# A change to a kernel

A Trainium2 kernel in Tile. Each change is traced through the code before it is run; then its result is given, and at the end why.

## The inputs

From the reference program:

~~~python
kernel_name = 'mk_seq_postln_d1_jaxref_r2_810fc7'
_drawn_inputs = setup_inputs
def setup_inputs(seed: int=0):
    np.random.seed(seed)
    _w = jnp.asarray
    def _L0_attn_setup():
        import jax, jax.numpy as jnp
        import numpy as np
        NUM_HEADS = 16
        key = jax.random.key(seed)
        kx, kq, kk, kv = jax.random.split(key, 4)
        N, S, D = (2, 2048, 512)
        scale = 1.0 / np.sqrt(D)
        x = jax.random.normal(kx, (N, S, D), dtype=jnp.float32)
        Wq = jax.random.normal(kq, (D, D), dtype=jnp.float32) * scale
        Wk = jax.random.normal(kk, (D, D), dtype=jnp.float32) * scale
        Wv = jax.random.normal(kv, (D, D), dtype=jnp.float32) * scale
        return {'x': x, 'Wq': Wq, 'Wk': Wk, 'Wv': Wv}
    _L0_attn_in = _L0_attn_setup()
    def _L0_ffn_setup():
        import jax, jax.numpy as jnp
        import numpy as np
        MAX_VAL = 100.0
        key = jax.random.key(seed)
        k1, k2, k3 = jax.random.split(key, 3)
        B, S, D_IN, D_OUT = (4, 4096, 512, 512)
        x = jax.random.normal(k1, (B, S, D_IN), dtype=jnp.float32)
        weights = jax.random.normal(k2, (D_OUT, D_IN), dtype=jnp.float32)
        scale = jnp.ones((D_OUT,), dtype=jnp.float32)
        bias = jax.random.normal(k3, (D_OUT,), dtype=jnp.float32)
        return {'x': x, 'weights': weights, 'scale': scale, 'bias': bias}
    _L0_ffn_in = _L0_ffn_setup()
    _d = {'L0_attn_x': _L0_attn_in['x'], 'L0_attn_Wq': _L0_attn_in['Wq'], 'L0_attn_Wk': _L0_attn_in['Wk'], 'L0_attn_Wv': _L0_attn_in['Wv'], 'L0_ffn_weights': _L0_ffn_in['weights'], 'L0_ffn_scale': _L0_ffn_in['scale'], 'L0_ffn_bias': _L0_ffn_in['bias']}
    _x0 = _d['L0_attn_x']
    _d['L0_attn_x'] = jax.random.normal(jax.random.fold_in(jax.random.key(seed), 1), (4, 2048, 512), dtype=_x0.dtype)
    del _x0
    return _d
def setup_inputs(seed=0):
    import zlib
    import numpy as np
    out = dict(_drawn_inputs(seed))
    spreads = {'L0_ffn_scale': (1.0, 0.2)}
    factors = {}
    for name, (base, spread) in spreads.items():
        noise = np.random.default_rng([zlib.crc32(name.encode()), seed]).standard_normal(out[name].shape)
        drawn = base * np.exp(spread * noise) if base else spread * noise
        out[name] = jnp.asarray(drawn.astype(out[name].dtype))
    for name, factor in factors.items():
        out[name] = (out[name] * factor).astype(out[name].dtype)
    return out
~~~

## The kernel

This version passes the check below.

~~~python
import math
from collections import defaultdict
from contextlib import ExitStack
import concourse.bass as bass
import concourse.tile as tile
from concourse import mybir
from concourse.bass import ds, ts
from concourse.masks import make_identity
from concourse._compat import with_exitstack
F32 = mybir.dt.float32
BF16 = mybir.dt.bfloat16
AF = mybir.ActivationFunctionType
ALU = mybir.AluOpType
AX = mybir.AxisListType
PSUM = bass.MemoryType.PSUM
@with_exitstack
def kernel_body(
    ctx: ExitStack,
    tc: tile.TileContext,
    x: bass.AP,
    wq: bass.AP,
    wk: bass.AP,
    wv: bass.AP,
    w_ffn: bass.AP,
    ffn_scale: bass.AP,
    ffn_bias: bass.AP,
    out: bass.AP,
):
    nc = tc.nc
    B, S, D = x.shape
    P = 128
    H = 16
    HD = D // H
    HG = 4
    NG = H // HG
    DC = D // P
    QB = 512
    NQB = S // QB
    NTQ = QB // P
    NT = S // P
    NKB = S // QB
    EPS = 1e-5
    MAX_VAL = 100.0
    SM_SCALE = 1.0 / math.sqrt(HD)
    STEPS = NQB * NT
    THIRDS = (0, 172, 344, D)
    LEAD = NT + 6
    ctx.enter_context(tc.manual_schedule())
    const = ctx.enter_context(tc.tile_pool(name="const", bufs=1))
    xpool = ctx.enter_context(tc.tile_pool(name="xpool", bufs=2))
    stage = ctx.enter_context(tc.tile_pool(name="stage", bufs=4))
    mpool = ctx.enter_context(tc.tile_pool(name="mpool", bufs=2))
    cpool = ctx.enter_context(tc.tile_pool(name="cpool", bufs=2))
    dram = ctx.enter_context(tc.tile_pool(name="dram", bufs=1, space=bass.MemoryType.DRAM))
    xtpool = ctx.enter_context(tc.tile_pool(name="xtpool", bufs=NQB))
    kpool = ctx.enter_context(tc.tile_pool(name="kpool", bufs=2))
    qpool = ctx.enter_context(tc.tile_pool(name="qpool", bufs=3))
    vpool = ctx.enter_context(tc.tile_pool(name="vpool", bufs=2))
    ppool = ctx.enter_context(tc.tile_pool(name="ppool", bufs=4))
    apool = ctx.enter_context(tc.tile_pool(name="apool", bufs=2))
    work = ctx.enter_context(tc.tile_pool(name="work", bufs=2))
    once = ctx.enter_context(tc.tile_pool(name="once", bufs=1))
    small = ctx.enter_context(tc.tile_pool(name="small", bufs=2))
    psum = ctx.enter_context(tc.tile_pool(name="psum", bufs=1, space=PSUM))
    ps = psum.tile([P, 8, QB], F32, name="ps")
    clock = {"PE": 0.0, "ACT": 0.0, "DVE": 0.0}
    free_at = [0.0] * 8
    form = [None]
    def take(engine="PE"):
        i = min(range(8), key=lambda k: free_at[k])
        clock[engine] = max(clock[engine], free_at[i])
        free_at[i] = math.inf
        return i
    def runs(shape, us):
        clock["PE"] += us + (0.1 if form[0] != shape else 0.0)
        form[0] = shape
    def spend(engine, us, ready=0.0):
        clock[engine] = max(clock[engine], ready) + us
        return clock[engine]
    def give(i, engine, us):
        free_at[i] = spend(engine, us, clock["PE"] + 0.2) + 0.1
    def cols_of(i, a, b):
        return ps[:, i, : a * b].rearrange("p (a b) -> p a b", a=a)
    ident = const.tile([P, P], F32, name="ident")
    make_identity(nc, ident)
    ident_bf = const.tile([P, P], BF16, name="ident_bf")
    nc.vector.tensor_copy(ident_bf, ident)
    ones_bf = const.tile([P, P], BF16, name="ones_bf")
    nc.vector.memset(ones_bf, 1.0)
    ones = const.tile([P, HD], F32, name="ones")
    nc.vector.memset(ones, 1.0)
    power = const.tile([P, NTQ], F32, name="power")
    nc.vector.memset(power, -0.5)
    eps_t = const.tile([P, 1], F32, name="eps_t")
    nc.vector.memset(eps_t, EPS)
    split = [const.tile([P, NTQ, HG, HD], BF16, name=f"split{i}") for i in range(2)]
    for t in split:
        nc.gpsimd.memset(t, 0.0)
    def load_weight(w, name):
        if name == "ws":
            raw = xpool.tile([P, DC, D], F32, tag="xg", name="raw_ws")
        else:
            raw = ppool.tile([P, DC, D], F32, tag="p", name=f"raw_{name}")
        nc.scalar.dma_start(out=raw, in_=w.rearrange("(c p) i -> p c i", p=P))
        return raw
    wT = {}
    def transpose_weight(name, ic):
        if ic == 0:
            wT[name] = const.tile([P, DC, D], F32, name=f"{name}T")
        i = take()
        pt = cols_of(i, DC, P)
        for oc in range(DC):
            nc.tensor.transpose(pt[:, oc, :], raws[name][:, oc, ts(ic, P)], ident)
        runs("full", 0.44)
        nc.scalar.copy(wT[name][:, ic, :].rearrange("p (c o) -> p c o", c=DC), pt)
        give(i, "ACT", 0.6)
    def sign_weights():
        ws = raws["ws"]
        nc.gpsimd.tensor_scalar(ws, ws, 0.0, 2.0, ALU.is_ge, ALU.mult)
        for oc in range(DC):
            nc.gpsimd.tensor_scalar(
                ws[:, oc, :], ws[:, oc, :], 1.0, scale_t[:, oc : oc + 1], ALU.subtract, ALU.mult
            )
    raws = {n: load_weight(w, n) for n, w in (("wk", wk), ("wq", wq))}
    scale_t = const.tile([P, DC], F32, name="scale_t")
    bias_bc = const.tile([P, D], F32, name="bias_bc")
    def load_rest():
        for n, w in (("wv", wv), ("ws", w_ffn)):
            raws[n] = load_weight(w, n)
        nc.sync.dma_start(out=scale_t, in_=ffn_scale.rearrange("(c p) -> p c", p=P))
        nc.sync.dma_start(out=bias_bc, in_=ffn_bias.partition_broadcast(P))
    xT = {}
    xin = {}
    res = {}
    xg = {}
    xc = {}
    kT = {}
    qT = {}
    vv = {}
    negm = {}
    parts = {}
    acc = {}
    last_p = {}
    outs = {}
    rec = {}
    coming = [(b, g, j) for b in range(B) for g in range(NQB) for j in range(NTQ)]
    def load_x():
        if coming:
            b, g, j = coming.pop(0)
            xin[b, g, j] = stage.tile([P, D], F32, tag="xs", name="xs")
            nc.sync.dma_start(out=xin[b, g, j], in_=x[b, ds(g * QB + j * P, P), :])
    def transpose_x(b, g, j):
        if j == 0:
            xT[b, g] = xtpool.tile([P, DC, QB], F32, tag="xT", name=f"xT_{b}_{g}")
        xs = xin.pop((b, g, j))
        i = take()
        pt = cols_of(i, DC, P)
        for c in range(DC):
            nc.tensor.transpose(pt[:, c, :], xs[:, ts(c, P)], ident)
        runs("full", 0.44)
        nc.scalar.copy(xT[b, g][:, :, ts(j, P)], pt)
        give(i, "ACT", 0.6)
        load_x()
    def piece(lhs, rhs, dst):
        i = take()
        pp = ps[:, i, :P]
        for c in range(DC):
            nc.tensor.matmul(
                pp, lhsT=lhs(c), rhs=rhs(c), start=(c == 0), stop=(c == DC - 1)
            )
        runs("full", 0.89)
        nc.scalar.copy(dst, pp)
        give(i, "ACT", 0.27)
    def tokens(n, t):
        return lambda c: xT[n // NG, t // NTQ][:, c, ts(t % NTQ, P)]
    def weights(name, n):
        return lambda c: wT[name][:, c, ts(n % NG, P)]
    def project_k(n, t):
        if n not in kT:
            kT[n] = kpool.tile([P, S], F32, tag="kT", name="kT")
        piece(weights("wk", n), tokens(n, t), kT[n][:, ts(t, P)])
    def project_q(n, t):
        qb, j = divmod(t, NTQ)
        if (n, qb) not in qT:
            qT[n, qb] = qpool.tile([P, QB], F32, tag="qT", name="qT")
        piece(weights("wq", n), tokens(n, t), qT[n, qb][:, ts(j, P)])
    def project_v(n, t):
        if n not in vv:
            vv[n] = vpool.tile([P, NT, P], F32, tag="vv", name="vv")
        piece(tokens(n, t), weights("wv", n), vv[n][:, t, :])
    def max_unit(n, qb, u, first):
        qc, kb = divmod(u, NKB)
        if u == 0:
            parts[n, qb] = small.tile([P, NTQ, HG, NKB], F32, tag="part", name="part")
        part = parts[n, qb]
        if n == qb == 0:
            kb, qc = divmod(u, NTQ)
        banks = [take() for _ in range(HG)]
        for h in range(HG):
            rows = slice(h * HD, (h + 1) * HD)
            nc.tensor.matmul(
                ps[:, banks[h], :], lhsT=qT[n, qb][rows, ts(qc, P)],
                rhs=kT[n][rows, ts(kb, QB)], start=True, stop=True,
            )
        runs("rows", 0.86)
        first()
        def row_max(h, src):
            nc.vector.tensor_reduce(
                part[:, qc, h : h + 1, kb], src, AX.X, ALU.max, negate=True
            )
        for h in range(HG - 1):
            row_max(h, ps[:, banks[h], :])
            give(banks[h], "DVE", 0.6)
        moved = mpool.tile([P, QB], F32, tag="moved", name="moved")
        nc.scalar.copy(moved, ps[:, banks[-1], :])
        give(banks[-1], "ACT", 0.6)
        def later():
            row_max(HG - 1, moved)
            spend("DVE", 0.6, clock["ACT"])
        return later
    def max_parts(n, qb):
        part = parts.pop((n, qb))
        i = take("DVE")
        nm = cols_of(i, NTQ, HG)
        sp = split[qb % 2]
        nc.vector.tensor_reduce(nm, part, AX.X, ALU.min)
        nc.vector.tensor_copy(sp[:, :, :, 0], nm)
        nc.vector.tensor_tensor(nm, nm, sp[:, :, :, 0], ALU.subtract)
        nc.vector.tensor_copy(sp[:, :, :, 1], nm)
        nc.vector.tensor_tensor(sp[:, :, :, 2], nm, sp[:, :, :, 1], ALU.subtract)
        free_at[i] = spend("DVE", 1.25)
    def max_rows(n, qb):
        sp = split[qb % 2]
        i = take()
        pt = ps[:, i, : QB // 2].bitcast(BF16)
        for qc in range(NTQ):
            nc.tensor.transpose(
                pt[:, ts(qc, P)], sp[:, qc, :, :].rearrange("p h d -> p (h d)"), ident_bf
            )
        negm[n, qb] = small.tile([P, QB], BF16, tag="negm", name="negm")
        runs("full", 0.23)
        nc.scalar.copy(negm[n, qb], pt)
        give(i, "ACT", 0.6)
    def scores(n, qb, kc):
        banks = [take() for _ in range(HG)]
        for h in range(HG):
            rows = slice(h * HD, (h + 1) * HD)
            nc.tensor.matmul(
                ps[:, banks[h], :], lhsT=ones_bf[rows, :], rhs=negm[n, qb][rows, :],
                start=True, stop=False,
            )
        for h in range(HG):
            rows = slice(h * HD, (h + 1) * HD)
            nc.tensor.matmul(
                ps[:, banks[h], :], lhsT=kT[n][rows, ts(kc, P)], rhs=qT[n, qb][rows, :],
                start=False, stop=True,
            )
        runs("rows", 1.08)
        p = ppool.tile([P, HG, QB], F32, tag="p", name="p")
        for h in range(HG):
            nc.scalar.activation(p[:, h, :], ps[:, banks[h], :], AF.Exp, scale=SM_SCALE)
            give(banks[h], "ACT", 0.49)
        return p
    def weighted(pair):
        b = take()
        pb = ps[:, b, :]
        for i, (n, qb, kc, p) in enumerate(pair):
            for h in range(HG):
                cols = slice(h * HD, (h + 1) * HD)
                nc.tensor.matmul(
                    pb[cols, :], lhsT=vv[n][:, kc, cols], rhs=p[:, h, :],
                    start=(i == 0), stop=(i == 1),
                )
        runs("cols", 1.75)
        n, qb, kc, _ = pair[0]
        if kc == 0:
            outs[n, qb] = once.tile([P, QB], F32, tag="oT", name="oT", bufs=2)
            nc.vector.tensor_copy(outs[n, qb], pb)
        else:
            nc.vector.tensor_tensor(outs[n, qb], pb, outs[n, qb], ALU.add)
        give(b, "DVE", 0.6)
    def add_up(n, qb, kc, p, before):
        if kc == 1:
            acc[n, qb] = apool.tile([P, HG, QB], F32, tag="acc", name="acc")
        if 0 < kc < NT - 1:
            a = acc[n, qb]
            nc.gpsimd.tensor_tensor(a, before if kc == 1 else a, p, ALU.add)
        if kc == NT - 1:
            last_p[n, qb] = p
    def denominators(n, qb):
        b = take()
        pd = ps[:, b, :]
        for i, p in enumerate((last_p.pop((n, qb)), acc.pop((n, qb)))):
            for h in range(HG):
                nc.tensor.matmul(
                    pd[h * HD : (h + 1) * HD, :], lhsT=ones, rhs=p[:, h, :],
                    start=(i == 0), stop=(i == 1),
                )
        dT = once.tile([P, QB], F32, tag="dT", name="dT")
        runs("cols", 1.74)
        nc.scalar.copy(dT, pd)
        give(b, "ACT", 0.6)
        acc[n, qb] = dT
    def turn_back(src):
        i = take()
        pt = cols_of(i, NTQ, P)
        for t in range(NTQ):
            nc.tensor.transpose(pt[:, t, :], src[:, ts(t, P)], ident)
        runs("full", 0.44)
        return i, pt.rearrange("p t (h r) -> p t h r", h=HG)
    def reciprocals(n, qb):
        i, pd = turn_back(acc.pop((n, qb)))
        rec[n, qb] = small.tile([P, NTQ, HG, 1], F32, tag="rec", name="rec")
        nc.vector.reciprocal(rec[n, qb], pd[:, :, :, 0:1])
        give(i, "DVE", 0.3)
    def load_columns(n, qb):
        b, g = divmod(n, NG)
        xc[n, qb] = cpool.tile([P, NTQ, P], F32, tag="xc", name="xc")
        nc.sync.dma_start(
            out=xc[n, qb],
            in_=x[b, ds(qb * QB, QB), ts(g, P)].rearrange("(j p) d -> p j d", p=P),
        )
    def add_attention(n, qb):
        b, g = divmod(n, NG)
        i, pt = turn_back(outs.pop((n, qb)))
        by = rec.pop((n, qb)).to_broadcast([P, NTQ, HG, HD])
        nc.vector.tensor_tensor(pt, pt, by, ALU.mult)
        cols = xc.pop((n, qb))
        heads = cols.rearrange("p t (h r) -> p t h r", h=HG)
        nc.vector.tensor_tensor(heads, pt, heads, ALU.add)
        give(i, "DVE", 1.25)
        if g == 0:
            res[b, qb] = dram.tile([QB, D], F32, tag=f"res{qb}", name=f"res_{b}_{qb}", bufs=2)
        nc.sync.dma_start(
            out=res[b, qb][:, ts(g, P)].rearrange("(j p) d -> p j d", p=P), in_=cols
        )
    class Finish:
        def __init__(self, b, g):
            self.b, self.g = b, g
            self.mv, self.rs, self.nb, self.nT = {}, {}, {}, {}
        def load(self):
            xg[self.b, self.g] = xpool.tile([P, NTQ, D], F32, tag="xg", name="xg")
            nc.sync.dma_start(
                out=xg[self.b, self.g],
                in_=res.pop((self.b, self.g)).rearrange("(j p) d -> p j d", p=P),
            )
        def row(self, j):
            return xg[self.b, self.g][:, j, :]
        def stats(self, i, j):
            if j == 0:
                self.mv[i] = small.tile([P, NTQ, 2], F32, tag=f"mv{i}", name="mv")
            st = small.tile([P, 6], F32, tag="st", name="st")
            nc.vector.bn_stats(st, self.row(j))
            nc.vector.bn_aggr(self.mv[i][:, j, :], st)
            spend("DVE", 0.85)
        def rstd(self, i):
            ve = small.tile([P, NTQ], F32, tag="ve", name="ve")
            nc.scalar.activation(ve, self.mv[i][:, :, 1], AF.Identity, bias=eps_t)
            self.rs[i] = small.tile([P, NTQ], F32, tag=f"rs{i}", name="rs")
            nc.gpsimd.tensor_tensor(self.rs[i], ve, power, ALU.pow)
        def shift(self, i):
            neg = small.tile([P, NTQ], F32, tag="neg", name="neg")
            nc.scalar.activation(neg, self.rs[i], AF.Identity, scale=-1.0)
            self.nb[i] = small.tile([P, NTQ], F32, tag=f"nb{i}", name="nb")
            for j in range(NTQ):
                nc.scalar.activation(
                    self.nb[i][:, j : j + 1], self.mv[i][:, j, 0:1], AF.Identity,
                    scale=neg[:, j : j + 1],
                )
            spend("ACT", 1.0)
        def norm(self, i, j):
            nc.scalar.activation(
                self.row(j), self.row(j), AF.Identity,
                bias=self.nb[i][:, j : j + 1], scale=self.rs[i][:, j : j + 1],
            )
            spend("ACT", 0.8)
        def turn(self, j):
            i = take()
            pt = cols_of(i, DC, P)
            for c in range(DC):
                nc.tensor.transpose(pt[:, c, :], self.row(j)[:, ts(c, P)], ident)
            runs("full", 0.44)
            self.nT[j] = work.tile([P, DC, P], F32, tag="nT", name="nT")
            nc.scalar.copy(self.nT[j], pt)
            give(i, "ACT", 0.6)
        def ffn(self, j, third):
            cols = slice(THIRDS[third], THIRDS[third + 1])
            i = take()
            py = ps[:, i, : cols.stop - cols.start]
            for c in range(DC):
                nc.tensor.matmul(
                    py, lhsT=self.nT[j][:, c, :], rhs=wT["ws"][:, c, cols],
                    start=(c == 0), stop=(c == DC - 1),
                )
            runs("full", 1.17)
            nc.vector.tensor_tensor(py, py, bias_bc[:, cols], ALU.add)
            nc.vector.tensor_scalar(py, py, MAX_VAL, -MAX_VAL, ALU.min, ALU.max)
            dst = self.row(j)[:, cols]
            nc.vector.tensor_tensor(dst, dst, py, ALU.add)
            give(i, "DVE", 1.1)
        def store(self):
            nc.sync.dma_start(
                out=out[self.b, ds(self.g * QB, QB), :].rearrange("(j p) d -> p j d", p=P),
                in_=xg.pop((self.b, self.g)),
            )
    N = B * NG
    total = N * STEPS
    ahead = {}
    behind = defaultdict(list)
    tasks = {"col": [], "small": [], "big": []}
    done = {}
    def at(step, f, *args):
        behind[step].append(lambda: f(*args))
    def task(kind, first, last, f, *args, after=None, gap=1):
        tasks[kind].append((last, first, len(tasks[kind]), f, args, after, gap))
        return kind, len(tasks[kind]) - 1
    def finish(b, qb, a, every, w, lag):
        f = Finish(b, qb)
        at(a, f.load)
        for j in range(NTQ):
            at(a + 2 + j, f.stats, 1, j)
        at(a + 6, f.rstd, 1)
        at(a + 7 + lag, f.shift, 1)
        for j in range(NTQ):
            t = a + 8 + lag + every * j
            at(t, f.norm, 1, j)
            turned = task("small", t + 1, t + 3, f.turn, j)
            for k in range(3):
                task("big", t + 2, t + w, f.ffn, j, k, after=turned)
            at(t + w, f.stats, 2, j)
        e = a + 9 + lag + every * (NTQ - 1) + w
        at(e, f.rstd, 2)
        at(e + 1 + lag, f.shift, 2)
        for j in range(NTQ):
            at(e + 2 + lag + j, f.norm, 2, j)
        at(e + 5 + lag, f.store)
    turned = {}
    start = -LEAD - 5
    for ic in range(DC):
        task("small", -10, -2, transpose_weight, "wv", ic)
        task("small", 4, 60, transpose_weight, "ws", ic)
    at(-LEAD - 2, load_rest)
    at(-8, sign_weights)
    for n in range(N):
        b, g = divmod(n, NG)
        s0 = n * STEPS
        ready = [s0 - STEPS + 1] * NQB
        for i in range(NQB):
            if g:
                break
            first = start if n == 0 else s0 - STEPS + (2, 10, 20, 31)[i]
            last = -LEAD + NTQ * i - (2 if i else 6) if n == 0 else first + 2 * NTQ
            for j in range(NTQ):
                turned[b, i, j] = task("small", first, last, transpose_x, b, i, j)
            ready[i] = first
        for t in range(NT):
            i, j = divmod(t, NTQ)
            free = s0 - STEPS + 1 if n else start
            task("big", max(free, ready[i]), s0 - LEAD - 1 + i * (1 if n else NTQ),
                 project_k, n, t, after=turned[b, i, j])
            last = s0 + NT * i - LEAD + NTQ * j - 1
            if n == 0 and i == 0:
                last = -LEAD - 1 + j
            if g == NG - 1:
                last = min(last, s0 + (0, 9, 19, 30)[i])
            task("big", max(s0 + NT * (i - 2), start), last, project_q, n, t,
                 after=turned[b, i, j])
            task("big", max(s0 - STEPS + 2, ready[i], -6), s0 + t if n == 0 else s0 - 1,
                 project_v, n, t, after=turned[b, i, j])
        for qb in range(NQB):
            first = s0 + NT * qb
            last = first + NT - 1
            ahead[first - 5] = n, qb
            task("small", first - 3, first - 3, max_rows, n, qb)
            at(last + 2, load_columns, n, qb)
            w = 0 if n == N - 1 else 4
            d = task("col", last + 3, last + 3 + w, denominators, n, qb)
            r = task("small", last + 4, last + 4 + w, reciprocals, n, qb, after=d)
            task("small", last + 5, last + 6 + w, add_attention, n, qb, after=r)
            if g == NG - 1:
                if b < B - 1:
                    every = 13 if b < B - 2 else 11
                    finish(b, qb, (b + 1) * NG * STEPS + 4 + qb * (5 * every - 1), every, every, 3)
                else:
                    finish(b, qb, last + 7, 3, 6, 1)
    def choose(s):
        steps = 0 <= s < total
        soon = s + 2 if 0 <= s + 1 < total else s + 1
        if not steps:
            most = {"col": 1, "small": 1, "big": 1}
        elif s % 2:
            most = {"small": 1, "big": 2}
        else:
            most = {"col": 1}
        chosen = []
        for kind in ("col", "small", "big"):
            if kind not in most:
                continue
            some = sorted(t for t in tasks[kind] if t[1] <= s and t[2] not in gone[kind])
            some = [t for t in some if t[5] is None or done.get(t[5], s) + t[6] <= s]
            must = [t for t in some if t[0] < soon]
            if s in ahead:
                some = must + [t for t in some if t not in must and t[3].__name__ != "ffn"]
            k = most[kind]
            if s < 0 and kind == "big" and len(some) > 1 and some[1][0] <= s + 4:
                k = 2
            some.sort(key=lambda t: (t[0] >= soon, t[0], t[1], t[2]))
            if k == 2 and len(must) < 2 and s >= 0:
                kinds = [t[3].__name__ == "ffn" for t in some]
                if kinds and (not kinds[0]) in kinds:
                    some.insert(1, some.pop(kinds.index(not kinds[0])))
            for t in sorted(some[: max(k, len(must))], key=lambda t: t[3].__name__ != "ffn"):
                gone[kind].add(t[2])
                done[kind, t[2]] = s
                chosen.append(t)
        return chosen
    for _ in range(4):
        load_x()
    for name in ("wk", "wq"):
        for ic in range(DC):
            transpose_weight(name, ic)
    gone = {kind: set() for kind in tasks}
    held = []
    before = None
    s = start
    while s < total or len(gone["big"]) < len(tasks["big"]) or s <= max(behind):
        now = None
        if 0 <= s < total:
            n, at_n = divmod(s, STEPS)
            qb, kc = divmod(at_n, NT)
            now = (n, qb, kc, scores(n, qb, kc))
        fillers = choose(s)
        if s < 0:
            for t in fillers:
                t[3](*t[4])
        later = None
        if 0 <= s + LEAD < total:
            n, at_n = divmod(s + LEAD, STEPS)
            first = (lambda: max_parts(*ahead[s])) if s in ahead else (lambda: None)
            later = max_unit(n, *divmod(at_n, NT), first)
        elif s in ahead:
            max_parts(*ahead[s])
        if s >= 0:
            for t in fillers:
                t[3](*t[4])
        if s % 2 == 0 and held:
            weighted(held)
            held = []
        if later is not None:
            later()
        if now is not None:
            add_up(*now, before)
            before = now[3]
            held.append(now)
        for f in behind[s]:
            f()
        s += 1
_INS = [
    "L0_attn_x",
    "L0_attn_Wq",
    "L0_attn_Wk",
    "L0_attn_Wv",
    "L0_ffn_weights",
    "L0_ffn_scale",
    "L0_ffn_bias",
]
_OUTS = [((4, 2048, 512), "float32")]
def kernel(**inputs):
    import numpy as _np
    import concourse.bacc as _bacc
    import concourse.tile as _tile
    from concourse import mybir as _mybir
    from concourse.bass_utils import run_bass_kernel_spmd as _run
    nc = _bacc.Bacc("TRN2", target_bir_lowering=False, num_devices=1)
    arrays, args = {}, []
    for name in _INS:
        a = _np.ascontiguousarray(inputs[name])
        arrays[f"in_{name}_dram"] = a
        args.append(nc.dram_tensor(f"in_{name}_dram", a.shape, _mybir.dt.from_np(a.dtype), kind="ExternalInput").ap())
    for i, (shape, dtype) in enumerate(_OUTS):
        dt = _mybir.dt.from_np(_np.dtype(dtype))
        args.append(nc.dram_tensor(f"out_{i}_dram", shape, dt, kind="ExternalOutput").ap())
    with _tile.TileContext(nc) as tc:
        kernel_body(tc, *args)
    r = _run(nc, [arrays], core_ids=[0])
    got = tuple(r.results[0][f"out_{i}_dram"] for i in range(len(_OUTS)))
    return got[0]
~~~

## The check

Each version is built for the chip and then run in the instruction-level simulator with its race detector on. The run must end, and the outputs must be finite and agree with the reference within bounds. A version can fail by a data race, a semaphore race, a deadlock, NaN or inf, wrong values, a read of memory that it has not written, or a refusal by the build. The simulator fills memory that was never written with NaN and refuses most reads of bytes that still belong to an earlier tile. Tile gives a tile its slot at its first write; tiles of one tag take their slots in the order in which the code first writes them, while other ready work may be reordered; a deadlock over slots is found when the kernel is built.

## Change 1, to the kernel above

~~~diff
--- before.py
+++ after.py
@@ -101,7 +101,9 @@
             raw = xpool.tile([P, DC, D], F32, tag="xg", name="raw_ws")
         else:
             raw = ppool.tile([P, DC, D], F32, tag="p", name=f"raw_{name}")
-        nc.scalar.dma_start(out=raw, in_=w.rearrange("(c p) i -> p c i", p=P))
+        rows = w.rearrange("(c p) i -> p c i", p=P)
+        for cols in [slice(0, D)] if name in ("wv", "ws") else [ts(ic, P) for ic in range(DC)]:
+            nc.scalar.dma_start(out=raw[:, :, cols], in_=rows[:, :, cols])
         return raw
     wT = {}
     def transpose_weight(name, ic):
@@ -241,6 +243,8 @@
         runs("full", 0.23)
         nc.scalar.copy(negm[n, qb], pt)
         give(i, "ACT", 0.6)
+    def is_last(n, qb):
+        return n == B * NG - 1 and qb == NQB - 1
     def scores(n, qb, kc):
         banks = [take() for _ in range(HG)]
         for h in range(HG):
@@ -273,6 +277,8 @@
                 )
         runs("cols", 1.75)
         n, qb, kc, _ = pair[0]
+        if is_last(n, qb) and kc >= NT // 2:
+            last_sums(pair)
         if kc == 0:
             outs[n, qb] = once.tile([P, QB], F32, tag="oT", name="oT", bufs=2)
             nc.vector.tensor_copy(outs[n, qb], pb)
@@ -282,23 +288,35 @@
     def add_up(n, qb, kc, p, before):
         if kc == 1:
             acc[n, qb] = apool.tile([P, HG, QB], F32, tag="acc", name="acc")
-        if 0 < kc < NT - 1:
+        if 0 < kc < (NT // 2 if is_last(n, qb) else NT - 1):
             a = acc[n, qb]
             nc.gpsimd.tensor_tensor(a, before if kc == 1 else a, p, ALU.add)
         if kc == NT - 1:
             last_p[n, qb] = p
+    def ones_times(b, p, start, stop):
+        for h in range(HG):
+            nc.tensor.matmul(
+                ps[h * HD : (h + 1) * HD, b, :], lhsT=ones, rhs=p[:, h, :],
+                start=start, stop=stop,
+            )
+        runs("cols", 0.86)
+    sums = []
+    def last_sums(pair):
+        for n, qb, kc, p in pair:
+            if kc == NT // 2:
+                sums.append(take())
+            ones_times(sums[0], p, kc == NT // 2, kc == NT - 1)
+            if kc == NT - 3:
+                ones_times(sums[0], acc.pop((n, qb)), False, False)
     def denominators(n, qb):
-        b = take()
-        pd = ps[:, b, :]
-        for i, p in enumerate((last_p.pop((n, qb)), acc.pop((n, qb)))):
-            for h in range(HG):
-                nc.tensor.matmul(
-                    pd[h * HD : (h + 1) * HD, :], lhsT=ones, rhs=p[:, h, :],
-                    start=(i == 0), stop=(i == 1),
-                )
+        if is_last(n, qb):
+            b = sums[0]
+        else:
+            b = take()
+            ones_times(b, last_p.pop((n, qb)), True, False)
+            ones_times(b, acc.pop((n, qb)), False, True)
         dT = once.tile([P, QB], F32, tag="dT", name="dT")
-        runs("cols", 1.74)
-        nc.scalar.copy(dT, pd)
+        nc.scalar.copy(dT, ps[:, b, :])
         give(b, "ACT", 0.6)
         acc[n, qb] = dT
     def turn_back(src):
@@ -315,6 +333,8 @@
         give(i, "DVE", 0.3)
     def load_columns(n, qb):
         b, g = divmod(n, NG)
+        if n == B * NG - 1:
+            return
         xc[n, qb] = cpool.tile([P, NTQ, P], F32, tag="xc", name="xc")
         nc.sync.dma_start(
             out=xc[n, qb],
@@ -325,10 +345,13 @@
         i, pt = turn_back(outs.pop((n, qb)))
         by = rec.pop((n, qb)).to_broadcast([P, NTQ, HG, HD])
         nc.vector.tensor_tensor(pt, pt, by, ALU.mult)
-        cols = xc.pop((n, qb))
+        last = n == B * NG - 1
+        cols = xg[b, qb][:, :, ts(g, P)] if last else xc.pop((n, qb))
         heads = cols.rearrange("p t (h r) -> p t h r", h=HG)
         nc.vector.tensor_tensor(heads, pt, heads, ALU.add)
         give(i, "DVE", 1.25)
+        if last:
+            return
         if g == 0:
             res[b, qb] = dram.tile([QB, D], F32, tag=f"res{qb}", name=f"res_{b}_{qb}", bufs=2)
         nc.sync.dma_start(
@@ -337,7 +360,20 @@
     class Finish:
         def __init__(self, b, g):
             self.b, self.g = b, g
-            self.mv, self.rs, self.nb, self.nT = {}, {}, {}, {}
+            self.mv, self.rs, self.nb, self.nT, self.rows_rs = {}, {}, {}, {}, {}
+        def load_last(self):
+            rows = ds(self.g * QB, QB)
+            t = xtpool.tile([P, NTQ, D], F32, tag="xT", name="xg_last")
+            done = slice(0, (NG - 1) * P)
+            nc.sync.dma_start(
+                out=t[:, :, done],
+                in_=res.pop((self.b, self.g))[:, done].rearrange("(j p) d -> p j d", p=P),
+            )
+            nc.sync.dma_start(
+                out=t[:, :, done.stop :],
+                in_=x[self.b, rows, done.stop :].rearrange("(j p) d -> p j d", p=P),
+            )
+            xg[self.b, self.g] = t
         def load(self):
             xg[self.b, self.g] = xpool.tile([P, NTQ, D], F32, tag="xg", name="xg")
             nc.sync.dma_start(
@@ -353,25 +389,29 @@
             nc.vector.bn_stats(st, self.row(j))
             nc.vector.bn_aggr(self.mv[i][:, j, :], st)
             spend("DVE", 0.85)
-        def rstd(self, i):
-            ve = small.tile([P, NTQ], F32, tag="ve", name="ve")
-            nc.scalar.activation(ve, self.mv[i][:, :, 1], AF.Identity, bias=eps_t)
-            self.rs[i] = small.tile([P, NTQ], F32, tag=f"rs{i}", name="rs")
-            nc.gpsimd.tensor_tensor(self.rs[i], ve, power, ALU.pow)
-        def shift(self, i):
-            neg = small.tile([P, NTQ], F32, tag="neg", name="neg")
-            nc.scalar.activation(neg, self.rs[i], AF.Identity, scale=-1.0)
-            self.nb[i] = small.tile([P, NTQ], F32, tag=f"nb{i}", name="nb")
-            for j in range(NTQ):
+        def rstd(self, i, a=0, z=NTQ):
+            ve = small.tile([P, z - a], F32, tag=f"ve{z - a}", name="ve")
+            nc.scalar.activation(ve, self.mv[i][:, a:z, 1], AF.Identity, bias=eps_t)
+            rs = small.tile([P, z - a], F32, tag=f"rs{i}{z - a}", name="rs", bufs=4 // (z - a) + 1)
+            nc.gpsimd.tensor_tensor(rs, ve, power[:, a:z], ALU.pow)
+            for j in range(a, z):
+                self.rs[i, j] = rs[:, j - a : j - a + 1]
+            self.rows_rs[i, a] = rs
+        def shift(self, i, a=0, z=NTQ):
+            neg = small.tile([P, z - a], F32, tag=f"neg{z - a}", name="neg")
+            nc.scalar.activation(neg, self.rows_rs.pop((i, a)), AF.Identity, scale=-1.0)
+            nb = small.tile([P, z - a], F32, tag=f"nb{i}{z - a}", name="nb", bufs=4 // (z - a) + 1)
+            for j in range(a, z):
+                self.nb[i, j] = nb[:, j - a : j - a + 1]
                 nc.scalar.activation(
-                    self.nb[i][:, j : j + 1], self.mv[i][:, j, 0:1], AF.Identity,
-                    scale=neg[:, j : j + 1],
+                    self.nb[i, j], self.mv[i][:, j, 0:1], AF.Identity,
+                    scale=neg[:, j - a : j - a + 1],
                 )
-            spend("ACT", 1.0)
+            spend("ACT", 0.25 + 0.2 * (z - a))
         def norm(self, i, j):
             nc.scalar.activation(
                 self.row(j), self.row(j), AF.Identity,
-                bias=self.nb[i][:, j : j + 1], scale=self.rs[i][:, j : j + 1],
+                bias=self.nb[i, j], scale=self.rs[i, j],
             )
             spend("ACT", 0.8)
         def turn(self, j):
@@ -380,7 +420,7 @@
             for c in range(DC):
                 nc.tensor.transpose(pt[:, c, :], self.row(j)[:, ts(c, P)], ident)
             runs("full", 0.44)
-            self.nT[j] = work.tile([P, DC, P], F32, tag="nT", name="nT")
+            self.nT[j] = work.tile([P, DC, P], F32, tag="nT", name="nT", bufs=4)
             nc.scalar.copy(self.nT[j], pt)
             give(i, "ACT", 0.6)
         def ffn(self, j, third):
@@ -398,6 +438,10 @@
             dst = self.row(j)[:, cols]
             nc.vector.tensor_tensor(dst, dst, py, ALU.add)
             give(i, "DVE", 1.1)
+        def store_tile(self, j):
+            nc.sync.dma_start(
+                out=out[self.b, ds(self.g * QB + j * P, P), :], in_=self.row(j)
+            )
         def store(self):
             nc.sync.dma_start(
                 out=out[self.b, ds(self.g * QB, QB), :].rearrange("(j p) d -> p j d", p=P),
@@ -434,6 +478,49 @@
         for j in range(NTQ):
             at(e + 2 + lag + j, f.norm, 2, j)
         at(e + 5 + lag, f.store)
+    def finish_last(qb, last):
+        f = Finish(B - 1, qb)
+        at(last - 9, f.load_last)
+        a = last + 7
+        if qb < NQB - 1:
+            for j in range(NTQ):
+                at(a + j // 2, f.stats, 1, j)
+            at(a + 2, f.rstd, 1)
+            at(a + 4, f.shift, 1)
+        else:
+            for j in range(NTQ):
+                at(total + 3, f.stats, 1, j)
+                at(total + 3, f.rstd, 1, j, j + 1)
+        ffns = []
+        for j in range(NTQ):
+            if qb < NQB - 1:
+                t = a + 5 + 2 * j
+                when, by, third = t + 1, t + 3, (t + 2, t + 6)
+                at(t, f.norm, 1, j)
+                at(t + 6, f.stats, 2, j)
+            else:
+                t = total + (3, 4, 7, 10)[j]
+                when = by = t + 1
+                third = (total + 6 + 3 * j, total + 6 + 3 * j)
+                at(t, f.shift, 1, j, j + 1)
+                at(t, f.norm, 1, j)
+                at(total + 8 + 3 * j, f.stats, 2, j)
+                at(total + 8 + 3 * j, f.rstd, 2, j, j + 1)
+                at(total + 10 + 3 * j, f.shift, 2, j, j + 1)
+                at(total + 10 + 3 * j, f.norm, 2, j)
+                at(total + 10 + 3 * j, f.store_tile, j)
+            turned = task("small", when, by, f.turn, j, after=ffns[j - 2] if j > 1 else None)
+            for k in range(3):
+                i = k if qb == NQB - 1 else 0
+                ffn = task("big", third[0] + i, third[1] + i, f.ffn, j, k, after=turned)
+            ffns.append(ffn)
+        if qb < NQB - 1:
+            e = a + 18
+            at(e, f.rstd, 2)
+            at(e + 2, f.shift, 2)
+            for j in range(NTQ):
+                at(e + 3 + j, f.norm, 2, j)
+            at(e + 7, f.store)
     turned = {}
     start = -LEAD - 5
     for ic in range(DC):
@@ -474,15 +561,17 @@
             task("small", first - 3, first - 3, max_rows, n, qb)
             at(last + 2, load_columns, n, qb)
             w = 0 if n == N - 1 else 4
-            d = task("col", last + 3, last + 3 + w, denominators, n, qb)
-            r = task("small", last + 4, last + 4 + w, reciprocals, n, qb, after=d)
-            task("small", last + 5, last + 6 + w, add_attention, n, qb, after=r)
+            d = last + 2 if is_last(n, qb) else last + 3
+            t = task("col", d, d + w, denominators, n, qb)
+            t = task("small", d + 1, d + 1 + w, reciprocals, n, qb, after=t)
+            e = d + 2 if is_last(n, qb) else d + 3
+            task("small", d + 2, e + w, add_attention, n, qb, after=t)
             if g == NG - 1:
                 if b < B - 1:
                     every = 13 if b < B - 2 else 11
                     finish(b, qb, (b + 1) * NG * STEPS + 4 + qb * (5 * every - 1), every, every, 3)
                 else:
-                    finish(b, qb, last + 7, 3, 6, 1)
+                    finish_last(qb, last)
     def choose(s):
         steps = 0 <= s < total
         soon = s + 2 if 0 <= s + 1 < total else s + 1
~~~

### Trace

1. Hunks in order.
   - `load_weight`: wk and wq load as four column DMAs into one raw tile.
   - `is_last` is new. `weighted` calls `last_sums` for the last block when kc >= 8. `add_up` stops at kc 7 there.
   - `ones_times`, `last_sums` and `denominators`: one PSUM bank, `sums[0]`, is held over several steps.
   - `load_columns` and `add_attention`: n = 15 skips xc and the res store and adds into `xg`.
   - `load_last`: a tile under tag "xT" (4 slots).
   - `rstd` and `shift`: column ranges, new tags ve1, neg1, rs11, rs21, nb11, nb21. nT has 4 bufs.
   - `store_tile`, `finish_last` and the denominators/reciprocals/add_attention times are new.

2. Weight load. For wk, `ts(ic, P)` with ic 0..3 covers columns 0..511 of `raw[:, :, cols]`. The source slice has the same shape, [128, 4, 128]. `transpose_weight` for ic reads `ts(ic, P)`, which is all four oc rows of one slice. Every byte is written before it is read.

3. Do the last denominators count every p once? For (15, 3), `add_up` at kc = 1 adds p0 and p1, and kc 2..7 follow, so acc holds p0..p7. Pairs reach `weighted` as (8,9), (10,11), (12,13), (14,15). kc 8 takes the bank with start=True. kc 9..13 accumulate. After kc = 13 = NT-3 acc is added with both flags false. kc 15 carries stop. All sixteen count once.

4. Can the open accumulation be broken? Each of the four h writes partitions 32h..32h+31, one quadrant, all 512 columns. The Trainium skill's PSUM page says start clears the bits of a bank on the quadrants written, so each h opens its own quadrant once. The bank's `free_at` is inf from `take()` until `give` in `denominators`, and `weighted` uses another bank, taken before. First take is at s = total-6; `max_unit` ended at s < total-22, so `scores` needs four of the seven others. No second group enters the bank.

5. Is the last pair issued before `denominators`? total = 1024. kc 15 is at s = 1023, appended to `held` after the weighted test. At s = 1024 (even) the pair runs. `denominators` has first = last+2 = 1025. Reciprocals follow at 1026, and add_attention at 1027 with deadline 1027; past total every kind is allowed each step and `must` forces them. `stats` for qb 3 sits in `behind[1027]`, which runs after the fillers, so it sees the attention added.

6. Earlier blocks of n = 15: last is odd. Denominators run at last+3 (even, col allowed), reciprocals at last+4 (odd), add_attention at last+6 (odd, the deadline). `stats` starts at a = last+7. It reads finished rows.

7. Who writes `xg[3, qb]`? `load_last` at last-9, ahead of add_attention. Columns 0..383 come from res, stored by n = 12, 13, 14; for qb 3, n = 14 stores by s0+9 and the load is at s0+54. For qb 0 the store is by s0-39 and the load at s0+6. Columns 384..511 come from x. The unwritten res columns are never read, and each byte is written once.

8. Can the "xT" slot wait for a later reader? The tile is 4×512×4 = 8192 bytes, as xT is. xT[3, i] last serves `project_q(15, ·)` or, for i = 0, `project_v(15, ·)`, due by s0 + (0, 9, 19, 30)[i]. The loads are at s0+6, +22, +38, +54. Each slot's readers come earlier in program order, so the wait ends.

9. Does `turn` waiting on `ffns[j-2]` push an ffn past `stats(2, j)`? For qb < 3 take t0 odd. turn0 runs at t0+2, two ffns of j = 0 at t0+4, the third at t0+6 with one of j = 1. Small is chosen before big, so turn2 waits until t0+8 = t2+4. The rest of j = 1 is at t0+8, the j = 2 ffns all at t0+10 = t2+6 (must), turn3 at t0+10, and j = 3 at t0+12 = t3+6. `stats(2, j)` is at t+6 behind the fillers: just in time.

10. The tail, qb 2 (t = total-5, -3, -1, +1): ffn0 at -1, -1, 0; ffn1 at +1, +2, +3; turn2 at +1; ffn2 at +4, +5, +5; turn3 at +4; ffn3 due +7, forced there. `stats(2, 3)` is at +7 and rstd at a+18 = +8. For qb 3, turns run at +4, +5, +9, +12 and ffns at 6+3j+k; `stats(2, j)` at 8+3j follows k = 2 of that step. Norm, turn, ffn, stats, rstd, shift, norm and store keep their order.

11. Slots. nT with 4 bufs: at +5 qb 3's turn1 needs the slot of qb 2's turn1, whose ffns ended at +3; at +9 turn2 needs qb 2's turn2, ended at +5. rs11 and rs21 have 5 bufs for four tiles. ve1 recycles once the Pool power has read it, which waits only on earlier ScalarE work. mv2 for qb 3 reuses qb 1's slot. None waits on a later instruction.

12. Space per partition, bytes. const: 512+256+256+128+32+32+2048+32768+32+2048 = 38112. xpool 16384, stage 8192, mpool 4096, cpool 4096, xtpool 32768, kpool 16384, qpool 6144, vpool 16384, ppool 32768, apool 16384, work 8192, once 6144. small: part 512, negm 2048, rec 128, mv 128, st 64, and 36 slots of 32 = 1152, making 4032. Total 210080. The skill's SBUF page gives 224 - 16 = about 208 KiB, or 212992. It fits by about 2,800 bytes, the narrowest margin here.

13. Operands. `heads` is now [128, 4, 4, 32] with t step 512 and partition step one row, in SBUF; pt is the only PSUM input. Scalars `rs[i, j]` and `nb[i, j]` are [128, 1] slices. `power[:, a:z]` has matching width, and Pool touches SBUF only. Legal.

14. No fault was found. The riskiest new access is `stats(1, j)` at total+3 reading `xg` just after add_attention; the deadline e = d+2 and `behind` running last close it. The held bank is closed by the infinite `free_at`. The remaining doubt is the space margin and the just-in-time ffn chain. The forecast is a pass.

Verdict before the run: it passes the check (chance of passing: 84 in 100).

### Result

The version passed the check. It also gave the right result on a Trainium2 chip.

## Why change 1 passed

A near version deadlocked:

~~~text
DeadlockException: Deadlock detected!
Tile nT_38693 (needed by I-38694, InstTensorCopy from kernel.py::424) is waiting for a slot of tag 'nT' (without tag= or offset=, a tile's tag is its name) of pool 'work' (bufs=2); all of that tag's slots are held by nT_38606, nT_38687.
If the tiles on a line above must be live at the same time, raise bufs= for their tag or give some of them another tag.
  line 672, in kernel: with _tile.TileContext(nc) as tc:
~~~

From that version to this one:

~~~diff
--- before.py
+++ after.py
@@ -421,5 +421,5 @@
                 nc.tensor.transpose(pt[:, c, :], self.row(j)[:, ts(c, P)], ident)
             runs("full", 0.44)
-            self.nT[j] = work.tile([P, DC, P], F32, tag="nT", name="nT")
+            self.nT[j] = work.tile([P, DC, P], F32, tag="nT", name="nT", bufs=4)
             nc.scalar.copy(self.nT[j], pt)
             give(i, "ACT", 0.6)
~~~

The place that could most easily have broken is tag `nT` in the tail. With total as step 0, the second-to-last block (`qb` 2) runs `turn` 2 at +1, and its three `ffn` calls come at +4, +5 and +5. Its `turn` 3 waits for `ffn` of tile 1, done at +3, so it runs at +4. The last block's `turn` 0 also has deadline +4, and `max(k, len(must))` lets both run in that step, with small tasks before big ones. Three `nT` tiles are then live. At +5 the last block's `turn` 1 precedes the remaining `ffn` calls, so four are live.

`bufs=4` holds exactly these four. The near version had the pool's two slots. Its message says `nT_38693` waits while `nT_38606` and `nT_38687` hold both. The ids 38687 and 38693 are six apart, which fits one copy and four transposes between two `turn` calls in one step. Likely these are tile 2 and tile 3 of `qb` 2, then tile 0 of `qb` 3; the message does not name the blocks.

The deciding rule comes from the message, the section on the check and the kernel's `tc.manual_schedule()`: a tile takes its slot at its first write, in code order, each engine issues its instructions in the order written, and the reads that would free a slot are written later, behind work that waits for that write. The `after=ffns[j - 2]` dependency limits live tiles only within one block, not across two.

The trace in hindsight. The forecast was right. Step 11 decided it, resting on step 10's timetable: `turn1` at +5 reuses the slot of `qb` 2's tile 1, whose `ffn` calls ended at +3, and `turn2` at +9 reuses that of tile 2, ended at +5. Both recount correctly. Step 11 leaves out the last block's tile 0 at +4, which reuses `qb` 2's tile 0, ended at 0, so that closes too. Step 9 gives its timetable for every `qb` below 3, but it holds only for `qb` 0 and 1, as step 10's times for `qb` 2 show; its conclusion still stands. Step 12's sum of 210080 bytes recounts, and so does a margin of about 2,800. Step 14 named `stats(1, j)` as riskiest, while the near run puts the tight spot at `nT`. The result settles step 14's two doubts for this build: the space fits, and the `ffn` chain gives correct values.

To carry over. When a change lets the tail of one block overlap the head of the next, count the live tiles of each shared tag across both blocks at every step, with writes placed before the later reads that free a slot, and compare the peak with `bufs`.
